# A change to a kernel

A Trainium2 kernel in Tile for eight cores. Each change is traced through the code before it is run; then its result is given, and at the end why.

## The inputs

From the reference program:

~~~python
kernel_name = 'mk_pixart_resid_d1_seqx_r2_bda9a6'
~~~

The reference program's inputs, by name, type and shape, before any split over the cores:

~~~text
x: bfloat16 [4, 1024, 512]
cond_1024: bfloat16 [4, 512]
ctx_1024: bfloat16 [4, 1024, 512]
L0_xcond_q_mu: bfloat16 [1, 1, 512]
L0_xcond_q_logsig: bfloat16 [1, 1, 512]
L0_xcond_lnkv_g: bfloat16 [512]
L0_xcond_lnkv_b: bfloat16 [512]
L0_xcond_lnq_g: bfloat16 [512]
L0_xcond_lnq_b: bfloat16 [512]
L0_xcond_lnm_g: bfloat16 [512]
L0_xcond_lnm_b: bfloat16 [512]
L0_xcond_lnp_g: bfloat16 [512]
L0_xcond_lnp_b: bfloat16 [512]
L0_xcond_wk: bfloat16 [512, 512]
L0_xcond_bk: bfloat16 [512]
L0_xcond_wv: bfloat16 [512, 512]
L0_xcond_bv: bfloat16 [512]
L0_xcond_wq: bfloat16 [512, 512]
L0_xcond_bq: bfloat16 [512]
L0_xcond_wu: bfloat16 [512, 512]
L0_xcond_bu: bfloat16 [512]
L0_xcond_w1: bfloat16 [512, 512]
L0_xcond_b1: bfloat16 [512]
L0_xcond_w2: bfloat16 [512, 512]
L0_xcond_b2: bfloat16 [512]
L0_ffn_w_router: bfloat16 [512]
L0_ffn_W_qkv: bfloat16 [1536, 512]
L0_ffn_W_out: bfloat16 [512, 512]
L0_ffn_g1: bfloat16 [512]
L0_ffn_g2: bfloat16 [512]
L0_ffn_W1: bfloat16 [1365, 512]
L0_ffn_W2: bfloat16 [1365, 512]
L0_ffn_W3: bfloat16 [512, 1365]
~~~

## The kernel

This version passes the check below. Parts that the changes do not touch are left out, as marked.

~~~python
import numpy as np
import ml_dtypes
from concourse import mybir, bass
from concourse.libnrt import TRN2_NUM_CORES_PER_NODE, PhysicalAddress, get_dma_mask_from_physical, logical_to_physical_core_id
from concourse.kernels.custom_comms.operand import DstId, remote_transfer
F32 = mybir.dt.float32
BF = mybir.dt.bfloat16
F16 = mybir.dt.float16
U32 = mybir.dt.uint32
A = mybir.AluOpType
AF = mybir.ActivationFunctionType
AX = mybir.AxisListType.X
# ... lines 13 to 15 left out
SC = float(np.float32(512.0 ** 0.5))
E_LOG = float(14 * np.log(2.0))
VS = float(2.0 ** 14)
EPS_A = 1e-8
# ... lines 20 to 31 left out
def _tables():
    p = np.arange(128)
    cols = []
    tie = []
    for r in range(8):
# ... lines 37 to 39 left out
        for kb in range(4):
            row = b * 1024 + h * 512 + kb * 128 + p
            t[:, 1 + 2 * kb] = row // 64
            t[:, 2 + 2 * kb] = row % 64
        t[0, 9] = 1.0
        t[:, 272:280] = p[:, None] + 128 * np.arange(8)[None, :]
        t[1, 10] = 1.0
# ... lines 47 to 57 stand in the diff
    for arm in tc.SwitchCoreId([mybir.EngineType.Pool], n=NODE):
        lg = arm.logical
        r = lg % 8
        taken = 0
        tr = []
        for src, dst, tgt, n, sem in plan(r):
            pd = logical_to_physical_core_id(lg - r + tgt, arm.node_id_4, trn_type="TRN2")
            free = get_dma_mask_from_physical(arm.pa.phys, pd) & ~taken
            mine = [e for e in range(16) if free >> e & 1][:n]
            assert len(mine) == n
            m = sum(1 << e for e in mine)
            taken |= m
            pa = PhysicalAddress.from_phys(pd)
            tr.append(remote_transfer(dst_ids=[DstId(rid=pa.rid, pnc=pa.pnc)], dma_engine_mask=m,
                                      remote_sem=sem.sem, src=src, dst=dst))
        cc.remote_dma_fused(tr)
        if after is not None and r == 0:
            after()
def kernel(tc, ins, outs):
    nc = tc.nc
    out = outs[0]
    V, S, G, PE = nc.vector, nc.scalar, nc.gpsimd, nc.tensor
    X = {k.replace("L0_xcond_", "").replace("L0_ffn_", "f_"): v for k, v in ins.items()}
    groups = [list(range(8))]
    tcols, ttie = _tables()
    tab = nc.inline_tensor(tcols, name="core_cols")
# ... lines 84 to 95 stand in the diff
        bp = pbm.__enter__()
        pam = tc.sbuf_pool(name="phasea", bufs=1)
        ap = pam.__enter__()
        def C(shape, dt, name):
            return cp.tile(shape, dt, name=name)
        def CA(shape, dt, name):
            return ap.tile(shape, dt, name=name)
        def CB(shape, dt, name):
            return bp.tile(shape, dt, name=name)
        def pa(name="pa"):
# ... lines 106 to 178 stand in the diff
        V.memset(ones16[:], 1.0)
        ones2 = C([2, 128], F16, "ones2")
        V.memset(ones2[:], 1.0)
        onesf = C([128, 128], F32, "onesf")
        V.memset(onesf[:], 1.0)
        id16 = C([128, 128], F16, "id16")
        V.tensor_copy(id16[:], idf[:])
        idb = C([128, 128], BF, "idb")
        V.tensor_copy(idb[:], idf[:])
        PT = psT.tile([128, 2, 4, 128], F16, name="PT")
        ptn = [0]
        def rstd(ve, name):
            rs = sp.tile([128, 1], F32, name="rs" + name, tag="rs")
            G.tensor_tensor(rs[:], ve, mhalf[:, 0:1], op=A.pow)
            return rs
        def bn_ln(src, name):
            st = sp.tile([128, 6], F32, name="st" + name, tag="st")
            V.bn_stats(st[:], src)
            mv = sp.tile([128, 2], F32, name="mv" + name, tag="mv")
            V.bn_aggr(mv[:], st[:])
            ve = sp.tile([128, 1], F32, name="ve" + name, tag="ve")
            V.tensor_scalar(ve[:], mv[:, 1:2], LN_EPS, None, op0=A.add)
            return mv[:, 0:1], rstd(ve[:], name)
        def sq_ln(src, ssum, name, want_var=False):
            nm = sp.tile([128, 2], F32, name="nm" + name, tag="nm")
            V.tensor_scalar(nm[:, 0:1], ssum, -1.0 / 512, None, op0=A.mult)
            ss = sp.tile([128, 1], F32, name="ssq" + name, tag="ssq")
            jk = wp.tile([128, 512], BF, name="jk", tag="jk")
            S.activation(jk[:], src, AF.Square, bias=nm[:, 0:1], accum_out=ss[:])
            ve = sp.tile([128, 1], F32, name="ve" + name, tag="ve")
            V.tensor_scalar(ve[:], ss[:], 1.0 / 512, LN_EPS, op0=A.mult, op1=A.add)
            return nm[:, 0:1], rstd(ve[:], name), ss
        def transpose_to(src16, dst_ap, name, eng):
            k = ptn[0]
            ptn[0] = 1 - k
            for c in range(4):
                PE.transpose(PT[:, k, c, :], src16[:, c * 128:(c + 1) * 128], id16[:])
            if eng == "v":
                V.tensor_copy(dst_ap, PT[:, k])
            else:
                S.copy(dst_ap, PT[:, k])
        zT = [CB([128, 4, 256], F16, "zT%d" % g) for g in range(2)]
        slots = [CB([128, 512], F32, "slots%d" % kb) for kb in range(4)]
        def make_z(kb, ssum, eng):
            nm, rs, _ = sq_ln(slots[kb][:], ssum, "z")
            z = wp.tile([128, 512], F16, name="z", tag="z")
# ... lines 225 to 230 stand in the diff
        colv = C([128, 32], F32, "colv")
        V.tensor_copy(colv[:, 0:nr], pcol[:, 0:nr])
        colb = C([128, 32], BF, "colb")
        V.tensor_copy(colb[:, 0:nr], pcol[:, 0:nr])
        col = {n: colv[:, 4 * i:4 * i + 4] for i, n in enumerate(names)}
        cbf = {n: colb[:, 4 * i:4 * i + 4] for i, n in enumerate(names)}
        M16 = CA([128, 4, 512], F16, "M16")
        N16 = ap.tile([128, 4, 512], F16, name="N16", tag="wkT")
        def fold(dst, lT, r):
            for i in range(4):
                p = pa("fold")
                for c in range(4):
# ... lines 243 to 267 stand in the diff
                PE.matmul(pbk[:, j:j + 1], lhsT=wqT[:, c, j * 128:(j + 1) * 128], rhs=cbf["bk"][:, c:c + 1], start=c == 0, stop=c == 3)
        bK = C([128, 4], F32, "bK")
        V.tensor_copy(bK[:], pbk[:, 0:4])
        KT = CB([128, 4, 1024], F16, "KT")
        Vp = CB([128, 8, 512], F16, "Vp")
# ... lines 273 to 277 left out
                V.tensor_scalar(KT[:, j, q * 512:(q + 1) * 512], p[:], bK[:, j:j + 1], col["lnq_g"][:, j:j + 1], op0=A.add, op1=A.mult)
        els = wp.tile([128, 512], F32, name="els", tag="t")
        S.activation(els[:], q_ls[:], AF.Exp)
        def slot_init(kb):
            mu, rs = bn_ln(xb[:, kb, :], "x")
            t = wp.tile([128, 512], F32, name="t", tag="s1")
            V.scalar_tensor_tensor(t[:], xb[:, kb, :], mu, els[:], op0=A.subtract, op1=A.mult)
            ssum = sp.tile([128, 1], F32, name="ssum", tag="ssum")
            V.scalar_tensor_tensor(slots[kb][:], t[:], rs[:], q_mu[:], op0=A.mult, op1=A.add, accum_out=ssum[:])
            make_z(kb, ssum[:], "s")
        kproj(0)
        slot_init(0)
        slot_init(1)
# ... lines 291 to 296 stand in the diff
            V.tensor_copy(h[:], src)
            l = wp.tile([2, 512], F32, name=name + "_l", tag="s2")
            V.tensor_tensor(l[:], src, h[:], op=A.subtract)
            V.tensor_scalar(l[:], l[:], tcl[0:2, 10:11], None, op0=A.mult)
            V.scalar_tensor_tensor(dst, h[:], tcl[0:2, 9:10], l[:], op0=A.mult, op1=A.add)
        bv2 = CA([128, 4, 2], BF, "bv2")
        V.tensor_copy(bv2[:], cbf["bv"].rearrange("p (c o) -> p c o", o=1).broadcast_to([128, 4, 2]))
# ... lines 304 to 310 left out
        def vproj(nb):
            p = pa("pv")
            for c in range(4):
                PE.matmul(p[:], lhsT=xinT[:, c, nb * 128:(nb + 1) * 128], rhs=N16[:, c, :], start=c == 0, stop=False)
            PE.matmul(p[:], lhsT=ones2[:], rhs=bV[:], start=False, stop=True)
            if nb % 2:
# ... lines 317 to 323 stand in the diff
                PE.matmul(ps2[0:2, :], lhsT=ones16[:], rhs=Vp[:, nb, :], start=nb == 0, stop=nb == 7)
# ... lines 325 to 336 stand in the diff
        pb = psD.tile([128, 8], F32, name="pb", tag="dn")
        for f in range(4):
# ... lines 339 to 346 stand in the diff
                PE.transpose(p12[:, 4 * w_ + c, 0:85], tlA[:, w_, c * 128:(c + 1) * 128], idb[0:85, 0:85])
        V.tensor_copy(w1T[:, :, 1280:1365], p12[:, 0:4, 0:85])
        V.tensor_copy(w2T[:, :, 1280:1365], p12[:, 4:8, 0:85])
# ... lines 350 to 490 stand in the diff
            pcm = tc.sbuf_pool(name="ffnp", bufs=1, side="right")
            fp = pcm.__enter__()
# ... lines 493 to 499 stand in the diff
            g2_r = bc("g2", row("f_g2"))
            hsnd = C([128, 4, 256], F16, "hsnd")
            rsnd = C([128, 1040], F16, "rsnd")
            h16 = C([128, 4, 512], F16, "h16")
            rw16 = C([128, 4, 1024], F16, "rw16")
            bo = C([128, 4, 512], BF, "bo")
            late = []
            for kb in range(4):
                x2 = fq.tile([128, 512], F32, name="x2", tag="x2", bufs=4)
# ... lines 509 to 520 stand in the diff
                V.tensor_tensor(r2[:], rs[:], rs[:], op=A.mult)
                ms = sp.tile([128, 1], F32, name="ms", tag="ms")
                V.scalar_tensor_tensor(ms[:], ss[:], 1.0 / 512, r2[:], op0=A.mult, op1=A.mult)
                ve = sp.tile([128, 1], F32, name="ve1", tag="ve")
                V.tensor_scalar(ve[:], ms[:], RMS_EPS, None, op0=A.add)
# ... lines 526 to 538 stand in the diff
                for kb in range(4):
# ... lines 540 to 549 stand in the diff
            for kb in range(4):
                V.tensor_scalar(P[:, kb, :], tcl[:, 16:272], rk[:, kb:kb + 1], None, op0=A.is_equal)
            hown = C([128, 4, 256], F16, "hown")
            for c2_ in range(2):
                ph = pa("ph")
                for ci in range(2):
                    c = 2 * c2_ + ci
                    for kb in range(4):
                        PE.matmul(ph[:, ci * 256:(ci + 1) * 256], lhsT=h16[:, kb, c * 128:(c + 1) * 128], rhs=P[:, kb, :], start=kb == 0, stop=kb == 3)
                v = ph[:].rearrange("p (c k) -> p c k", c=2)
                cs = slice(2 * c2_, 2 * c2_ + 2)
# ... lines 561 to 567 stand in the diff
                pi = psD.tile([128, 8], F32, name="pi", tag="dn")
                for kb in range(4):
                    PE.matmul(pi[:, 0:2], lhsT=P[:, kb, oth * 128:(oth + 1) * 128], rhs=gid[:, kb, :], start=kb == 0, stop=kb == 3)
                for hf in range(2):
                    pw = pa("pw")
                    for kb in range(4):
                        PE.matmul(pw[:], lhsT=P[:, kb, oth * 128:(oth + 1) * 128], rhs=rw16[:, kb, hf * 512:(hf + 1) * 512], start=kb == 0, stop=kb == 3)
                    if oth:
                        S.copy(rsnd[:, hf * 512:(hf + 1) * 512], pw[:])
                    else:
                        V.tensor_copy(xown[:, hf * 512:(hf + 1) * 512], pw[:])
                if oth:
                    V.tensor_copy(rsnd[:, 1024:1026], pi[:, 0:2])
# ... lines 581 to 588 stand in the diff
            V.tensor_tensor(hT[:], hown[:], hrcv[:], op=A.add)
            QT = C([128, 4, 128], F16, "QT")
            KT2 = C([128, 4, 256], F16, "KT2")
            V2 = C([128, 2, 512], F16, "V2")
            pq = pa("pq")
# ... lines 594 to 614 left out
            for hp_ in range(8):
                j, o = hp_ // 2, (hp_ % 2)
                h0 = 4 * j + 2 * o
# ... lines 618 to 624 stand in the diff
                    pscs.append(psc)
                V.tensor_scalar(nmx[:, h0:h0 + 2], mx[:, h0:h0 + 2], -aT, None, op0=A.mult)
                pe_ = fp.tile([128, 2, 256], F16, name="pexp", tag="pexp", bufs=2)
                for i in range(2):
                    S.activation(pe_[:, i, :], pscs[i][:, 0:256], AF.Exp, bias=nmx[:, h0 + i:h0 + i + 1], scale=aT, accum_out=sm[:, h0 + i:h0 + i + 1])
                k = ptn[0]
                ptn[0] = 1 - k
# ... lines 632 to 645 left out
            gix = C([128, 1], F32, "gix")
# ... lines 647 to 660 left out
            jk = wp.tile([128, 512], BF, name="jk", tag="jk")
# ... lines 662 to 672 left out
            for fb in range(3):
# ... lines 674 to 681 left out
                for a_, b_, n in segs:
                    sl = slice(a_ * 128, b_ * 128)
                    th = wp.tile([128, 512], F32, name="th", tag="t")
                    S.activation(th[0:n, sl], pu[0:n, sl], AF.Tanh, scale=0.5)
                    t2 = wp.tile([128, 512], F32, name="t2", tag="s2")
                    V.scalar_tensor_tensor(t2[0:n, sl], th[0:n, sl], 1.0, pu[0:n, sl], op0=A.add, op1=A.mult)
                    V.tensor_tensor(gT[0:n, 4 * fb + a_:4 * fb + b_, :].rearrange("p f k -> p (f k)"), t2[0:n, sl], pv[0:n, sl], op=A.mult)
            p3o = pa("p3o")
            for f in range(11):
                n = min(128, 1365 - f * 128)
# ... lines 692 to 702 stand in the diff
        of = out.rearrange("b n d -> (b n) d")
        for r in range(8):
# ... lines 705 to 707 stand in the diff
~~~

## The check

Each version is built for the chip and then run in the instruction-level simulator with its race detector on. The run must end, and the outputs must be finite and agree with the reference within bounds. A version can fail by a data race, a semaphore race, a deadlock, NaN or inf, wrong values, a read of memory that it has not written, or a refusal by the build. The simulator fills memory that was never written with NaN and refuses most reads of bytes that still belong to an earlier tile. Tile gives a tile its slot at its first write; tiles of one tag take their slots in the order in which the code first writes them, while other ready work may be reordered; a deadlock over slots is found when the kernel is built.

## Change 1, to the kernel above

~~~diff
--- before.py
+++ after.py
@@ -47,11 +47,11 @@
         t[:, 16:144] = 128 * h + np.arange(128)[None, :]
         t[:, 144:272] = 128 * (1 - h) + np.arange(128)[None, :]
         cols.append(t)
-        q = np.zeros((128, 4, 1024), np.float32)
+        q = np.zeros((128, 5, 512), np.float32)
         for kb in range(4):
             i = kb * 128 + p
-            q[:, kb, :512] = np.where(np.arange(512)[None, :] < i[:, None], -1e-30, 0.0)
-            q[:, kb, 512:] = -1e-30 if h == 1 else 0.0
+            q[:, kb, :] = np.where(np.arange(512)[None, :] < i[:, None], -1e-30, 0.0)
+        q[:, 4] = -1e-30 if h == 1 else 0.0
         tie.append(q)
     return np.stack(cols), np.stack(tie)
 def p2p(tc, cc, plan, after=None):
@@ -84,12 +84,12 @@
     tabt = nc.inline_tensor(ttie.astype(ml_dtypes.bfloat16), name="core_tie")
     ident = nc.inline_tensor(np.eye(128, dtype=np.float32), name="ident_f32")
     trin = nc.inline_tensor(np.where(np.arange(128)[None, :] <= np.arange(128)[:, None], 0.0, NEG).astype(ml_dtypes.bfloat16), name="tri_bf16")
+    zeros = nc.inline_tensor(np.zeros((1, 7 * 2048), ml_dtypes.bfloat16), name="zeros")
     pid = nc.sync.partition_id()
     with tc.sbuf_pool(name="const", bufs=1) as cp, \
          tc.sbuf_pool(name="work", bufs=2) as wp, \
          tc.sbuf_pool(name="small", bufs=4) as sp, \
-         tc.psum_pool(name="psL", bufs=2) as psL, \
-         tc.psum_pool(name="psA", bufs=4) as psA, \
+         tc.psum_pool(name="psA", bufs=6) as psA, \
          tc.psum_pool(name="psT", bufs=1) as psT, \
          tc.psum_pool(name="psD", bufs=1) as psD:
         pbm = tc.sbuf_pool(name="iterp", bufs=1, side="right")
@@ -106,73 +106,64 @@
             return psA.tile([128, 512], F32, name=name, tag="pa")
         def row(n):
             return X[n].rearrange("(o d) -> o d", o=1)
+        cur = [C]
+        def bc(name, src, pool=None):
+            t = (pool or cur[0])([128, 512], BF, "bc_" + name)
+            nc.sync.dma_start(out=t[:], in_=src.broadcast_to([128, 512]))
+            return t
         cb = CA([128, 8, 512], BF, "cb")
-        ctxv = X["ctx_1024"].rearrange("a (k p) d -> p (a k) d", p=128)
-        for q in range(4):
-            nc.scalar.dma_start(out=cb[:, 2 * q:2 * q + 2, :], in_=ctxv[:, 2 * q:2 * q + 2, :])
         wkT = ap.tile([128, 4, 512], BF, name="wkT", tag="wkT")
         wqT = CA([128, 4, 512], BF, "wqT")
         wvT = CA([128, 4, 512], BF, "wvT")
+        wu = CA([128, 4, 512], BF, "wu")
+        xb = C([128, 4, 512], BF, "xb")
         idf = C([128, 128], F32, "idf")
-        nc.sync.dma_start(out=idf[:], in_=ident[:, :])
-        nc.sync.dma_start_transpose(out=wkT[:], in_=X["wk"][:, :])
-        nc.sync.dma_start_transpose(out=wqT[:], in_=X["wq"][:, :])
-        nc.sync.dma_start_transpose(out=wvT[:], in_=X["wv"][:, :])
-        xb = C([128, 4, 512], BF, "xb")
-        nc.scalar.dma_start(out=xb[:], in_=X["x"].rearrange("a (k p) d -> p (a k) d", p=128))
-        wu = CA([128, 4, 512], BF, "wu")
-        nc.scalar.dma_start(out=wu[:], in_=X["wu"].rearrange("(c p) j -> p c j", p=128))
         tcl = C([128, 280], F32, "tcl")
-        nc.scalar.dma_start(out=tcl[:], in_=tab[bass.ds(nc.scalar.partition_id(), 1), :, :].rearrange("o p c -> p (o c)"))
         rows = CA([32, 128], BF, "rows")
-        names = ["lnkv_g", "lnkv_b", "bk", "bv", "lnq_g", "lnm_b", "b1"]
-        for i, n in enumerate(names):
-            nc.gpsimd.dma_start(out=rows[4 * i:4 * i + 4, :], in_=X[n].rearrange("(c p) -> c p", p=128))
-        cur = [C]
-        def bc(name, src, pool=None):
-            t = (pool or cur[0])([128, 512], BF, "bc_" + name)
-            nc.scalar.dma_start(out=t[:], in_=src.broadcast_to([128, 512]))
-            return t
-        q_ls = bc("qls", X["q_logsig"].rearrange("a b d -> (a b) d"), CA)
-        q_mu = bc("qmu", X["q_mu"].rearrange("a b d -> (a b) d"), CA)
+        w1 = CB([128, 4, 512], BF, "w1")
+        w2 = CB([128, 4, 512], BF, "w2")
         bu2 = CA([2, 512], BF, "bu2")
-        nc.scalar.dma_start(out=bu2[:], in_=row("bu").broadcast_to([2, 512]))
         sq_ = C([128, 4, 192], BF, "sq_")
         so_ = C([128, 4, 64], BF, "so_")
         s1_ = C([128, 4, 160], BF, "s1_")
         s2_ = C([128, 4, 160], BF, "s2_")
         s3_ = C([128, 10, 64], BF, "s3_")
+        tlA = wp.tile([85, 2, 512], BF, name="tlA", tag="s2")
+        t3in = C([64, 85], BF, "t3in")
+        mask = C([128, 256], BF, "mask")
+        ctxv = X["ctx_1024"].rearrange("a (k p) d -> p (a k) d", p=128)
+        for q in range(4):
+            nc.scalar.dma_start(out=cb[:, 2 * q:2 * q + 2, :], in_=ctxv[:, 2 * q:2 * q + 2, :])
+        nc.sync.dma_start(out=idf[:], in_=ident[:, :])
+        nc.sync.dma_start_transpose(out=wkT[:], in_=X["wk"][:, :])
+        names = ["lnkv_g", "lnkv_b", "bk", "bv", "lnq_g", "lnm_b", "b1"]
+        for i, n in enumerate(names):
+            nc.sync.dma_start(out=rows[4 * i:4 * i + 4, :], in_=X[n].rearrange("(c p) -> c p", p=128))
+        nc.sync.dma_start_transpose(out=wqT[:], in_=X["wq"][:, :])
+        nc.sync.dma_start(out=xb[:], in_=X["x"].rearrange("a (k p) d -> p (a k) d", p=128))
+        q_ls = bc("qls", X["q_logsig"].rearrange("a b d -> (a b) d"), CA)
+        q_mu = bc("qmu", X["q_mu"].rearrange("a b d -> (a b) d"), CA)
+        nc.sync.dma_start(out=tcl[:], in_=tab[bass.ds(pid, 1), :, :].rearrange("o p c -> p (o c)"))
+        nc.sync.dma_start_transpose(out=wvT[:], in_=X["wv"][:, :])
+        nc.sync.dma_start(out=wu[:], in_=X["wu"].rearrange("(c p) j -> p c j", p=128))
+        nc.sync.dma_start(out=bu2[:], in_=row("bu").broadcast_to([2, 512]))
         nc.sync.dma_start_transpose(out=sq_[:], in_=X["f_W_qkv"][:, :])
         nc.sync.dma_start_transpose(out=so_[:], in_=X["f_W_out"][:, :])
         nc.sync.dma_start_transpose(out=s3_[:], in_=X["f_W3"][:, 0:1280])
         nc.sync.dma_start_transpose(out=s1_[:], in_=X["f_W1"][bass.ds(pid * 160, 160), :])
         nc.sync.dma_start_transpose(out=s2_[:], in_=X["f_W2"][bass.ds(pid * 160, 160), :])
-        w1 = CB([128, 4, 512], BF, "w1")
-        nc.scalar.dma_start(out=w1[:], in_=X["w1"].rearrange("(c p) j -> p c j", p=128))
-        w2 = CB([128, 4, 512], BF, "w2")
-        nc.scalar.dma_start(out=w2[:], in_=X["w2"].rearrange("(c p) j -> p c j", p=128))
+        nc.sync.dma_start(out=w1[:], in_=X["w1"].rearrange("(c p) j -> p c j", p=128))
+        nc.sync.dma_start(out=w2[:], in_=X["w2"].rearrange("(c p) j -> p c j", p=128))
         b2_r = bc("b2", row("b2"), lambda s_, d_, n_: wp.tile(s_, d_, name=n_, tag="jk"))
         cd_r = bc("cond", X["cond_1024"][:, :], lambda s_, d_, n_: wp.tile(s_, d_, name=n_, tag="jk"))
-        c2 = CB([128, 512], F32, "c2")
-        G.tensor_tensor(c2[:], b2_r[:], cd_r[:], op=A.add)
         gm_r = bc("gm", row("lnm_g"))
         lg_r = bc("lnpg", row("lnp_g"))
         lb_r = bc("lnpb", row("lnp_b"))
-        tlA = wp.tile([85, 2, 512], BF, name="tlA", tag="s2")
-        nc.scalar.dma_start(out=tlA[:, 0, :], in_=X["f_W1"][1280:1365, :])
-        nc.scalar.dma_start(out=tlA[:, 1, :], in_=X["f_W2"][1280:1365, :])
-        t3in = CA([64, 85], BF, "t3in")
-        nc.scalar.dma_start(out=t3in[:], in_=X["f_W3"][:, 1280:1365])
-        mask = C([128, 256], BF, "mask")
-        nc.scalar.dma_start(out=mask[:, 0:128], in_=trin[:, :])
-        gat = C([128, 7, 4, 512], BF, "gat")
-        fin = C([128, 8, 512], BF, "fin")
+        nc.sync.dma_start(out=tlA[:, 0, :], in_=X["f_W1"][1280:1365, :])
+        nc.sync.dma_start(out=tlA[:, 1, :], in_=X["f_W2"][1280:1365, :])
+        nc.sync.dma_start(out=t3in[:], in_=X["f_W3"][:, 1280:1365])
+        nc.sync.dma_start(out=mask[:, 0:128], in_=trin[:, :])
         fidx = C([128, 8], F32, "fidx")
-        gv = gat[:].rearrange("p a b c -> p a (b c)").bitcast(F32)
-        for k in range(7):
-            (G if k < 4 else V).memset(gv[:, k], 0.0)
-        V.memset(fin[:].rearrange("p a b -> p (a b)").bitcast(F32), 0.0)
-        V.tensor_copy(fidx[:], tcl[:, 272:280])
         mhalf = C([128, 8], F32, "mhalf")
         V.memset(mhalf[:], -0.5)
         ones16 = C([128, 2], F16, "ones16")
@@ -225,6 +216,8 @@
             V.tensor_scalar(z[:], slots[kb][:], nm, rs[:], op0=A.add, op1=A.mult)
             g, kl = kb // 2, kb % 2
             transpose_to(z, zT[g][:, :, kl * 128:(kl + 1) * 128], "z", eng)
+        warm = sp.tile([128, 1], F32, name="warm", tag="warm")
+        S.activation(warm[:], mhalf[:, 0:1], AF.Exp)
         pcol = psD.tile([128, 32], BF, name="pcol", tag="dn")
         nr = 4 * len(names)
         PE.transpose(pcol[:, 0:nr], rows[0:nr, :], idb[0:nr, 0:nr])
@@ -243,25 +236,26 @@
                     PE.matmul(p[:], lhsT=lT[:, c, i * 128:(i + 1) * 128], rhs=r[:, c, :], start=c == 0, stop=c == 3)
                 S.copy(dst[:, i, :], p[:])
         xinT = CA([128, 4, 1024], F16, "xinT")
-        def ctx_ln(nb):
-            mu, rs = bn_ln(cb[:, nb, :], "c")
-            xz = wp.tile([128, 512], F16, name="xz", tag="z1")
-            V.tensor_scalar(xz[:], cb[:, nb, :], mu, rs[:], op0=A.subtract, op1=A.mult)
-            k = ptn[0]
-            ptn[0] = 1 - k
+        def ctx_ln(pr):
+            xp = psA.tile([128, 4, 2, 128], F16, name="xp", tag="pa")
+            for i in range(2):
+                nb = 2 * pr + i
+                mu, rs = bn_ln(cb[:, nb, :], "c")
+                xz = wp.tile([128, 512], F16, name="xz", tag="z1")
+                V.tensor_scalar(xz[:], cb[:, nb, :], mu, rs[:], op0=A.subtract, op1=A.mult)
+                for c in range(4):
+                    PE.transpose(xp[:, c, i, :], xz[:, c * 128:(c + 1) * 128], id16[:])
             for c in range(4):
-                PE.transpose(PT[:, k, c, :], xz[:, c * 128:(c + 1) * 128], id16[:])
-            for c in range(4):
-                d = xinT[:, c, nb * 128:(nb + 1) * 128]
+                d = xinT[:, c, pr * 256:(pr + 1) * 256].rearrange("p (i t) -> p i t", i=2)
                 if c % 2:
-                    V.tensor_scalar(d, PT[:, k, c, :], col["lnkv_g"][:, c:c + 1], col["lnkv_b"][:, c:c + 1], op0=A.mult, op1=A.add)
+                    V.tensor_scalar(d, xp[:, c], col["lnkv_g"][:, c:c + 1], col["lnkv_b"][:, c:c + 1], op0=A.mult, op1=A.add)
                 else:
-                    S.activation(d, PT[:, k, c, :], AF.Identity, scale=col["lnkv_g"][:, c:c + 1], bias=col["lnkv_b"][:, c:c + 1])
-        for nb in range(4):
-            ctx_ln(nb)
+                    S.activation(d, xp[:, c], AF.Identity, scale=col["lnkv_g"][:, c:c + 1], bias=col["lnkv_b"][:, c:c + 1])
+        for pr in range(2):
+            ctx_ln(pr)
         fold(M16, wkT, wqT)
-        for nb in range(4, 8):
-            ctx_ln(nb)
+        for pr in range(2, 4):
+            ctx_ln(pr)
         pbk = psD.tile([128, 8], F32, name="pbk", tag="dn")
         for j in range(4):
             for c in range(4):
@@ -291,6 +285,134 @@
         kproj(1)
         slot_init(2)
         slot_init(3)
+        SX = [[C([128, 2, 2, 2, 4], F32, "SX%d%d" % (it, q)) for q in range(2)] for it in range(3)]
+        scx = C([128, 2, 4], F32, "scx")
+        hrcv = C([128, 4, 256], F16, "hrcv")
+        rrcv = C([128, 1040], F16, "rrcv")
+        dum = C([128, 2], F32, "dum")
+        V.memset(dum[:], 0.0)
+        E = [CB([128, 8, 256], F16, "E%d" % g) for g in range(2)]
+        z1T = [CB([128, 4, 256], F16, "z1T%d" % g) for g in range(2)]
+        geT = [CB([128, 4, 256], F16, "geT%d" % g) for g in range(2)]
+        epsV = C([2, 512], F16, "epsV")
+        b1f = C([128, 4], F32, "b1f")
+        c2 = CB([128, 512], F32, "c2")
+        t3s = C([85, 64], BF, "t3s")
+        def pair(cc, src, dst, n, k):
+            p2p(tc, cc, lambda r: [(src, dst, r ^ 1, n, cc.sems[k])])
+            cc.wait_inc(cc.sems[k], n, acquire=[dst])
+        def logits(it, g, pr):
+            L = psA.tile([128, 2, 256], F32, name="L", tag="pa")
+            for i in range(2):
+                nb = 2 * pr + i
+                for c in range(4):
+                    PE.matmul(L[:, i, :], lhsT=KT[:, c, nb * 128:(nb + 1) * 128], rhs=zT[g][:, c, :], start=c == 0, stop=c == 3)
+            q, o = pr // 2, 2 * (pr % 2)
+            sx = SX[it][q]
+            V.tensor_reduce(sx[:, 0, g, 0, o:o + 2], L[:], axis=AX, op=A.max)
+            nb_ = sp.tile([128, 2], F32, name="nbias", tag="nbias")
+            V.tensor_scalar(nb_[:], sx[:, 0, g, 0, o:o + 2], -SC, E_LOG, op0=A.mult, op1=A.add)
+            for i in range(2):
+                S.activation(E[g][:, 2 * pr + i, :], L[:, i, :], AF.Exp, bias=nb_[:, i:i + 1], scale=SC, accum_out=sx[:, 0, g, 1, o + i:o + i + 1])
+        def weights(it, q):
+            sx = SX[it][q]
+            m_all = sx[:, :, :, 0, :].rearrange("p a g n -> p (a g) n")
+            s_all = sx[:, :, :, 1, :].rearrange("p a g n -> p (a g) n")
+            M = sp.tile([128, 4], F32, name="M", tag="M")
+            V.tensor_reduce(M[:], sx[:, :, :, 0, :].rearrange("p a g n -> p n (a g)"), axis=AX, op=A.max)
+            d = sp.tile([128, 4, 4], F32, name="d", tag="d")
+            V.tensor_tensor(d[:], m_all, M[:].rearrange("p (o n) -> p o n", o=1).broadcast_to([128, 4, 4]), op=A.subtract)
+            e = sp.tile([128, 4, 4], F32, name="e", tag="e")
+            S.activation(e[:], d[:], AF.Exp, scale=SC)
+            es = sp.tile([128, 4, 4], F32, name="es", tag="es")
+            V.tensor_tensor(es[:], e[:], s_all, op=A.mult)
+            ss = sp.tile([128, 4], F32, name="ss", tag="ss")
+            V.tensor_reduce(ss[:], es[:].rearrange("p s n -> p n s"), axis=AX, op=A.add)
+            rs = sp.tile([128, 4], F32, name="rS", tag="rS")
+            V.reciprocal(rs[:], ss[:])
+            w = sp.tile([128, 2, 4], F32, name="w", tag="w")
+            V.scalar_tensor_tensor(w[:], e[:, 0:2, :], VS, rs[:].rearrange("p (o n) -> p o n", o=1).broadcast_to([128, 2, 4]), op0=A.mult, op1=A.mult)
+            for g in range(2):
+                for i in range(4):
+                    nb = 4 * q + i
+                    V.tensor_scalar(E[g][:, nb, :], E[g][:, nb, :], w[:, g, i:i + 1], None, op0=A.mult)
+        def upd(g, dn):
+            us = [pa("u") for _ in range(2)]
+            for q in range(2):
+                for kl in range(2):
+                    kb = 2 * g + kl
+                    for i in range(4):
+                        nb = 4 * q + i
+                        lh = E[g][:, nb, kl * 128:(kl + 1) * 128]
+                        PE.matmul(us[kl][:], lhsT=lh, rhs=Vp[:, nb, :], start=nb == 0, stop=False)
+                        PE.matmul(dn[:, 2 * kb + q:2 * kb + q + 1], lhsT=lh, rhs=ones16[:, 0:1], start=i == 0, stop=i == 3)
+            for kl in range(2):
+                PE.matmul(us[kl][:], lhsT=ones2[:], rhs=epsV[:], start=False, stop=True)
+            return us
+        def mlp_in(g, us, dn):
+            s1ps = []
+            for kl in range(2):
+                kb = 2 * g + kl
+                dd = sp.tile([128, 1], F32, name="dd", tag="dd")
+                V.tensor_scalar(dd[:], dn[:, 2 * kb:2 * kb + 1], 1024 * EPS_A * VS, None, op0=A.add)
+                dd2 = sp.tile([128, 1], F32, name="dd2", tag="dd2")
+                V.tensor_tensor(dd2[:], dd[:], dn[:, 2 * kb + 1:2 * kb + 2], op=A.add)
+                rd = sp.tile([128, 1], F32, name="rd", tag="rd")
+                V.reciprocal(rd[:], dd2[:])
+                s1 = wp.tile([128, 512], F32, name="s1", tag="s1")
+                ssum = sp.tile([128, 1], F32, name="ssum", tag="ssum")
+                V.scalar_tensor_tensor(s1[:], us[kl][:], rd[:], slots[kb][:], op0=A.mult, op1=A.add, accum_out=ssum[:])
+                nm, rs, _ = sq_ln(s1[:], ssum[:], "s1")
+                tz = wp.tile([128, 512], F32, name="tz", tag="t")
+                V.scalar_tensor_tensor(tz[:], s1[:], nm, gm_r[:], op0=A.add, op1=A.mult)
+                z1 = wp.tile([128, 512], F16, name="z1", tag="z1")
+                V.tensor_scalar(z1[:], tz[:], rs[:], None, op0=A.mult)
+                s1p = bp.tile([128, 512], F32, name="s1p", tag="s1p%d" % kb, bufs=1)
+                G.tensor_tensor(s1p[:], s1[:], c2[:], op=A.add)
+                s1ps.append(s1p)
+                transpose_to(z1, z1T[g][:, :, kl * 128:(kl + 1) * 128], "z1", "s")
+            return s1ps
+        def mlp(it, g, s1ps):
+            for f2 in range(2):
+                hp = psA.tile([128, 2, 256], F32, name="hp", tag="pa")
+                for i in range(2):
+                    f = 2 * f2 + i
+                    for c in range(4):
+                        PE.matmul(hp[:, i, :], lhsT=w1[:, c, f * 128:(f + 1) * 128], rhs=z1T[g][:, c, :], start=c == 0, stop=c == 3)
+                    S.activation(geT[g][:, f, :], hp[:, i, :], AF.Gelu, bias=b1f[:, f:f + 1])
+            for kl in range(2):
+                kb = 2 * g + kl
+                wo = pa("wo")
+                for f in range(4):
+                    PE.matmul(wo[:], lhsT=geT[g][:, f, kl * 128:(kl + 1) * 128], rhs=w2[:, f, :], start=f == 0, stop=f == 3)
+                s2 = wp.tile([128, 512], F32, name="s2", tag="s2")
+                ssum = sp.tile([128, 1], F32, name="ssum", tag="ssum")
+                V.scalar_tensor_tensor(s2[:], wo[:], 1.0, s1ps[kl][:], op0=A.mult, op1=A.add, accum_out=ssum[:])
+                nm, rs, _ = sq_ln(s2[:], ssum[:], "s2")
+                t = wp.tile([128, 512], F32, name="t", tag="t")
+                V.scalar_tensor_tensor(t[:], s2[:], nm, lg_r[:], op0=A.add, op1=A.mult)
+                ssum2 = sp.tile([128, 1], F32, name="ssum2", tag="ssum2")
+                V.scalar_tensor_tensor(slots[kb][:], t[:], rs[:], lb_r[:], op0=A.mult, op1=A.add, accum_out=ssum2[:])
+                if it < 2:
+                    make_z(kb, ssum2[:], "s")
+        def soft(it, cc, base):
+            for pr in range(4):
+                logits(it, 0, pr)
+            for q in range(2):
+                logits(it, 1, 2 * q)
+                logits(it, 1, 2 * q + 1)
+                pair(cc, SX[it][q][:, 0], SX[it][q][:, 1], 4, base + q)
+                weights(it, q)
+        def update(it):
+            dn = psD.tile([128, 8], F32, name="dn", tag="dn")
+            u0 = upd(0, dn)
+            a0 = mlp_in(0, u0, dn)
+            u1 = upd(1, dn)
+            a1 = mlp_in(1, u1, dn)
+            mlp(it, 0, a0)
+            mlp(it, 1, a1)
+        with tc.collective(replica_groups=groups, shared_outs=[t[:] for t in SX[0]], sems=2, alternate_barrier_sems=True) as cc:
+            soft(0, cc, 0)
         fold(N16, wvT, wu)
         def hilo(dst, src, name):
             h = wp.tile([2, 512], F16, name=name + "_h", tag="z")
@@ -317,7 +439,6 @@
                 V.tensor_copy(Vp[:, nb, :], p[:])
             else:
                 S.copy(Vp[:, nb, :], p[:])
-        epsV = C([2, 512], F16, "epsV")
         def eps_rows():
             ps2 = pa("ps2")
             for nb in range(8):
@@ -325,12 +446,6 @@
             ev = wp.tile([2, 512], F32, name="ev", tag="t")
             V.tensor_scalar(ev[:], ps2[0:2, :], VS * EPS_A, None, op0=A.mult)
             hilo(epsV[:], ev[:], "evr")
-        b1f = C([128, 4], F32, "b1f")
-        qkvT = C([128, 4, 1536], BF, "qkvT")
-        woT = C([128, 4, 512], BF, "woT")
-        w1T = C([128, 4, 1376], BF, "w1T")
-        w2T = C([128, 4, 1376], BF, "w2T")
-        w3T = C([128, 11, 512], BF, "w3T")
         for nb in range(8):
             vproj(nb)
         eps_rows()
@@ -339,8 +454,18 @@
             for c in range(4):
                 PE.matmul(pb[:, f:f + 1], lhsT=w1[:, c, f * 128:(f + 1) * 128], rhs=cbf["lnm_b"][:, c:c + 1], start=c == 0, stop=c == 3)
         V.tensor_tensor(b1f[:], pb[:, 0:4], col["b1"], op=A.add)
+        G.tensor_tensor(c2[:], b2_r[:], cd_r[:], op=A.add)
+        pam.__exit__(None, None, None)
+        pgm = tc.sbuf_pool(name="gatp", bufs=1)
+        gp = pgm.__enter__()
+        qkvT = gp.tile([128, 4, 1536], BF, name="qkvT")
+        woT = gp.tile([128, 4, 512], BF, name="woT")
+        w1T = gp.tile([128, 4, 1376], BF, name="w1T")
+        w2T = gp.tile([128, 4, 1376], BF, name="w2T")
+        w3T = gp.tile([128, 11, 512], BF, name="w3T")
+        gat = gp.tile([128, 7, 4, 512], BF, name="gat")
+        fin = gp.tile([128, 8, 512], BF, name="fin")
         V.tensor_scalar(mask[:, 128:256], onesf[:], tcl[:, 0:1], None, op0=A.mult)
-        t3s = C([85, 64], BF, "t3s")
         p12 = psD.tile([128, 8, 88], BF, name="p12", tag="dn")
         for w_ in range(2):
             for c in range(4):
@@ -350,141 +475,20 @@
         p3 = psD.tile([128, 64], BF, name="p3", tag="dn")
         PE.transpose(p3[0:85, :], t3in[:], idb[0:64, 0:64])
         V.tensor_copy(t3s[:], p3[0:85, :])
-        pam.__exit__(None, None, None)
-        pem = tc.sbuf_pool(name="ep", bufs=1)
-        ep = pem.__enter__()
-        SX = [[C([128, 2, 2, 2, 4], F32, "SX%d%d" % (it, q)) for q in range(2)] for it in range(3)]
-        scx = C([128, 2, 4], F32, "scx")
-        hrcv = C([128, 4, 256], F16, "hrcv")
-        rrcv = C([128, 1040], F16, "rrcv")
-        dum = C([128, 2], F32, "dum")
-        V.memset(dum[:], 0.0)
+        nc.sync.dma_start(out=gat[:].rearrange("p a b c -> p (a b c)"), in_=zeros[:, :].broadcast_to([128, 7 * 2048]))
+        nc.sync.dma_start(out=fin[:].rearrange("p a b -> p (a b)"), in_=zeros[:, 0:4096].broadcast_to([128, 4096]))
+        V.tensor_copy(fidx[:], tcl[:, 272:280])
+        update(0)
         ffw = [(qkvT[:], sq_[:]), (woT[:], so_[:]), (w3T[:, 0:10, :], s3_[:]), (w1T[:, :, 0:1280], s1_[:]), (w2T[:, :, 0:1280], s2_[:]),
                (w3T[0:85, 10:11, :], t3s[:].rearrange("p (c i) -> p c i", c=1))]
-        shared = [t[:] for a in SX for t in a] + [t[:] for t in (scx, hrcv, rrcv, gat, fin, fidx, dum, qkvT, woT, w1T, w2T, w3T)]
-        E = [ep.tile([128, 8, 256], F16, name="E%d" % g) for g in range(2)]
-        z1T = [ep.tile([128, 4, 256], F16, name="z1T%d" % g) for g in range(2)]
-        geT = [ep.tile([128, 4, 256], F16, name="geT%d" % g) for g in range(2)]
-        fsum = [0]
-        with tc.collective(replica_groups=groups, shared_outs=shared, sems=12) as cc:
-            def pair(src, dst, n, k):
-                p2p(tc, cc, lambda r: [(src, dst, r ^ 1, n, cc.sems[k])])
-                cc.wait_inc(cc.sems[k], n, acquire=[dst])
-            def ffw_send(ks):
-                for k in ks:
-                    fsum[0] += cc.remote_dma_broadcast_einops(ffw[k][0], ffw[k][1], remote_sem=cc.sems[11], repeat="R p c i -> S p c (R i)")
-            for it in range(3):
-                def logits(g, pr):
-                    L = psL.tile([128, 2, 256], F32, name="L", tag="L")
-                    for i in range(2):
-                        nb = 2 * pr + i
-                        for c in range(4):
-                            PE.matmul(L[:, i, :], lhsT=KT[:, c, nb * 128:(nb + 1) * 128], rhs=zT[g][:, c, :], start=c == 0, stop=c == 3)
-                    q, o = pr // 2, 2 * (pr % 2)
-                    sx = SX[it][q]
-                    V.tensor_reduce(sx[:, 0, g, 0, o:o + 2], L[:], axis=AX, op=A.max)
-                    nb_ = sp.tile([128, 2], F32, name="nbias", tag="nbias")
-                    V.tensor_scalar(nb_[:], sx[:, 0, g, 0, o:o + 2], -SC, E_LOG, op0=A.mult, op1=A.add)
-                    for i in range(2):
-                        S.activation(E[g][:, 2 * pr + i, :], L[:, i, :], AF.Exp, bias=nb_[:, i:i + 1], scale=SC, accum_out=sx[:, 0, g, 1, o + i:o + i + 1])
-                def weights(q):
-                    sx = SX[it][q]
-                    m_all = sx[:, :, :, 0, :].rearrange("p a g n -> p (a g) n")
-                    s_all = sx[:, :, :, 1, :].rearrange("p a g n -> p (a g) n")
-                    M = sp.tile([128, 4], F32, name="M", tag="M")
-                    V.tensor_reduce(M[:], sx[:, :, :, 0, :].rearrange("p a g n -> p n (a g)"), axis=AX, op=A.max)
-                    d = sp.tile([128, 4, 4], F32, name="d", tag="d")
-                    V.tensor_tensor(d[:], m_all, M[:].rearrange("p (o n) -> p o n", o=1).broadcast_to([128, 4, 4]), op=A.subtract)
-                    e = sp.tile([128, 4, 4], F32, name="e", tag="e")
-                    S.activation(e[:], d[:], AF.Exp, scale=SC)
-                    es = sp.tile([128, 4, 4], F32, name="es", tag="es")
-                    V.tensor_tensor(es[:], e[:], s_all, op=A.mult)
-                    ss = sp.tile([128, 4], F32, name="ss", tag="ss")
-                    V.tensor_reduce(ss[:], es[:].rearrange("p s n -> p n s"), axis=AX, op=A.add)
-                    rs = sp.tile([128, 4], F32, name="rS", tag="rS")
-                    V.reciprocal(rs[:], ss[:])
-                    w = sp.tile([128, 2, 4], F32, name="w", tag="w")
-                    V.scalar_tensor_tensor(w[:], e[:, 0:2, :], VS, rs[:].rearrange("p (o n) -> p o n", o=1).broadcast_to([128, 2, 4]), op0=A.mult, op1=A.mult)
-                    for g in range(2):
-                        for i in range(4):
-                            nb = 4 * q + i
-                            V.tensor_scalar(E[g][:, nb, :], E[g][:, nb, :], w[:, g, i:i + 1], None, op0=A.mult)
-                for pr in range(4):
-                    logits(0, pr)
-                for q in range(2):
-                    logits(1, 2 * q)
-                    logits(1, 2 * q + 1)
-                    pair(SX[it][q][:, 0], SX[it][q][:, 1], 4, 2 * it + q)
-                    weights(q)
-                if it == 0:
-                    ffw_send([0, 1, 2, 5, 3, 4])
-                dn = psD.tile([128, 8], F32, name="dn", tag="dn")
-                def upd(g):
-                    us = [pa("u") for _ in range(2)]
-                    for q in range(2):
-                        for kl in range(2):
-                            kb = 2 * g + kl
-                            for i in range(4):
-                                nb = 4 * q + i
-                                lh = E[g][:, nb, kl * 128:(kl + 1) * 128]
-                                PE.matmul(us[kl][:], lhsT=lh, rhs=Vp[:, nb, :], start=nb == 0, stop=False)
-                                PE.matmul(dn[:, 2 * kb + q:2 * kb + q + 1], lhsT=lh, rhs=ones16[:, 0:1], start=i == 0, stop=i == 3)
-                    for kl in range(2):
-                        PE.matmul(us[kl][:], lhsT=ones2[:], rhs=epsV[:], start=False, stop=True)
-                    return us
-                def mlp_in(g, us):
-                    s1ps = []
-                    for kl in range(2):
-                        kb = 2 * g + kl
-                        dd = sp.tile([128, 1], F32, name="dd", tag="dd")
-                        V.tensor_scalar(dd[:], dn[:, 2 * kb:2 * kb + 1], 1024 * EPS_A * VS, None, op0=A.add)
-                        dd2 = sp.tile([128, 1], F32, name="dd2", tag="dd2")
-                        V.tensor_tensor(dd2[:], dd[:], dn[:, 2 * kb + 1:2 * kb + 2], op=A.add)
-                        rd = sp.tile([128, 1], F32, name="rd", tag="rd")
-                        V.reciprocal(rd[:], dd2[:])
-                        s1 = wp.tile([128, 512], F32, name="s1", tag="s1")
-                        ssum = sp.tile([128, 1], F32, name="ssum", tag="ssum")
-                        V.scalar_tensor_tensor(s1[:], us[kl][:], rd[:], slots[kb][:], op0=A.mult, op1=A.add, accum_out=ssum[:])
-                        nm, rs, _ = sq_ln(s1[:], ssum[:], "s1")
-                        tz = wp.tile([128, 512], F32, name="tz", tag="t")
-                        V.scalar_tensor_tensor(tz[:], s1[:], nm, gm_r[:], op0=A.add, op1=A.mult)
-                        z1 = wp.tile([128, 512], F16, name="z1", tag="z1")
-                        V.tensor_scalar(z1[:], tz[:], rs[:], None, op0=A.mult)
-                        s1p = ep.tile([128, 512], F32, name="s1p", tag="s1p%d" % kb, bufs=1)
-                        G.tensor_tensor(s1p[:], s1[:], c2[:], op=A.add)
-                        s1ps.append(s1p)
-                        transpose_to(z1, z1T[g][:, :, kl * 128:(kl + 1) * 128], "z1", "s")
-                    return s1ps
-                def mlp(g, s1ps):
-                    for f2 in range(2):
-                        hp = psL.tile([128, 2, 256], F32, name="hp", tag="L")
-                        for i in range(2):
-                            f = 2 * f2 + i
-                            for c in range(4):
-                                PE.matmul(hp[:, i, :], lhsT=w1[:, c, f * 128:(f + 1) * 128], rhs=z1T[g][:, c, :], start=c == 0, stop=c == 3)
-                            S.activation(geT[g][:, f, :], hp[:, i, :], AF.Gelu, bias=b1f[:, f:f + 1])
-                    for kl in range(2):
-                        kb = 2 * g + kl
-                        wo = pa("wo")
-                        for f in range(4):
-                            PE.matmul(wo[:], lhsT=geT[g][:, f, kl * 128:(kl + 1) * 128], rhs=w2[:, f, :], start=f == 0, stop=f == 3)
-                        s2 = wp.tile([128, 512], F32, name="s2", tag="s2")
-                        ssum = sp.tile([128, 1], F32, name="ssum", tag="ssum")
-                        V.scalar_tensor_tensor(s2[:], wo[:], 1.0, s1ps[kl][:], op0=A.mult, op1=A.add, accum_out=ssum[:])
-                        nm, rs, _ = sq_ln(s2[:], ssum[:], "s2")
-                        t = wp.tile([128, 512], F32, name="t", tag="t")
-                        V.scalar_tensor_tensor(t[:], s2[:], nm, lg_r[:], op0=A.add, op1=A.mult)
-                        ssum2 = sp.tile([128, 1], F32, name="ssum2", tag="ssum2")
-                        V.scalar_tensor_tensor(slots[kb][:], t[:], rs[:], lb_r[:], op0=A.mult, op1=A.add, accum_out=ssum2[:])
-                        if it < 2:
-                            make_z(kb, ssum2[:], "s")
-                u0 = upd(0)
-                a0 = mlp_in(0, u0)
-                u1 = upd(1)
-                a1 = mlp_in(1, u1)
-                mlp(0, a0)
-                mlp(1, a1)
-            pem.__exit__(None, None, None)
+        shared = [t[:] for a in SX[1:] for t in a] + [t[:] for t in (scx, hrcv, rrcv, gat, fin, fidx, dum, qkvT, woT, w1T, w2T, w3T)]
+        with tc.collective(replica_groups=groups, shared_outs=shared, sems=10, alternate_barrier_sems=True) as cc:
+            fsum = 0
+            for k in (0, 1, 2, 5, 3, 4):
+                fsum += cc.remote_dma_broadcast_einops(ffw[k][0], ffw[k][1], remote_sem=cc.sems[9], repeat="R p c i -> S p c (R i)")
+            for it in range(1, 3):
+                soft(it, cc, 2 * it - 2)
+                update(it)
             fpm = tc.sbuf_pool(name="ffnq", bufs=1)
             fq = fpm.__enter__()
             pbm.__exit__(None, None, None)
@@ -493,7 +497,7 @@
             def C(shape, dt, name):
                 return fp.tile(shape, dt, name=name)
             cur[0] = C
-            tie = fq.tile([128, 4, 1024], BF, name="tie")
+            tie = fq.tile([128, 5, 512], BF, name="tie")
             nc.sync.dma_start(out=tie[:], in_=tabt[bass.ds(pid, 1), :, :, :].rearrange("o p k c -> p (o k) c"))
             wr_r = bc("wr", row("f_w_router"))
             g1_r = bc("g1", row("f_g1"))
@@ -509,12 +513,12 @@
                 ssum = sp.tile([128, 1], F32, name="ssum", tag="ssum")
                 V.scalar_tensor_tensor(x2[:], slots[kb][:], 1.0, xb[:, kb, :], op0=A.mult, op1=A.add, accum_out=ssum[:])
                 nm, rs, ss = sq_ln(x2[:], ssum[:], "x2")
-                xl = fq.tile([128, 512], F32, name="xl", tag="xl", bufs=4)
+                xl = fp.tile([128, 512], F32, name="xl", tag="xl", bufs=4)
                 V.tensor_scalar(xl[:], x2[:], nm, rs[:], op0=A.add, op1=A.mult)
                 junk = wp.tile([128, 512], F32, name="junk", tag="t")
                 V.scalar_tensor_tensor(junk[:], xl[:], 1.0, wr_r[:], op0=A.mult, op1=A.mult, accum_out=scx[:, 0, kb:kb + 1])
                 late.append((x2, xl, rs, ss))
-            pair(scx[:, 0], scx[:, 1], 4, 6)
+            pair(cc, scx[:, 0], scx[:, 1], 4, 4)
             for kb in range(4):
                 x2, xl, rs, ss = late[kb]
                 r2 = sp.tile([128, 1], F32, name="r2", tag="r2")
@@ -526,13 +530,14 @@
                 r1 = rstd(ve[:], "r1")
                 V.scalar_tensor_tensor(h16[:, kb, :], xl[:], r1[:], g1_r[:], op0=A.mult, op1=A.mult)
                 S.copy(rw16[:, kb, 0:512], xl[:])
+            for kb in range(4):
+                x2, xl, rs, ss = late[kb]
                 base = x2
                 G.tensor_tensor(base[:], x2[:], xl[:], op=A.add)
                 S.copy(rw16[:, kb, 512:1024], base[:])
                 S.copy(bo[:, kb, :], base[:])
             gid = C([128, 4, 2], F16, "gid")
             V.tensor_copy(gid[:], tcl[:, 1:9].rearrange("p (k a) -> p k a", a=2))
-            srow = C([128, 1024], F32, "srow")
             rkh = C([128, 2, 4], F32, "rkh")
             for hh in range(2):
                 pr_ = pa("prow")
@@ -540,10 +545,9 @@
                     dg = fp.tile([128, 128], F32, name="dg", tag="dg", bufs=2)
                     V.tensor_scalar(dg[:], idf[:], scx[:, hh, kb:kb + 1], None, op0=A.mult)
                     PE.matmul(pr_[:, kb * 128:(kb + 1) * 128], lhsT=onesf[:], rhs=dg[:], start=True, stop=True)
-                S.copy(srow[:, hh * 512:(hh + 1) * 512], pr_[:])
                 for kb in range(4):
-                    junk = fp.tile([128, 512], BF, name="junk2", tag="junk2", bufs=2)
-                    V.scalar_tensor_tensor(junk[:], srow[:, hh * 512:(hh + 1) * 512], scx[:, 0, kb:kb + 1], tie[:, kb, hh * 512:(hh + 1) * 512], op0=A.subtract, op1=A.is_gt, accum_out=rkh[:, hh, kb:kb + 1])
+                    junk = wp.tile([128, 512], BF, name="junk2", tag="jk")
+                    V.scalar_tensor_tensor(junk[:], pr_[:], scx[:, 0, kb:kb + 1], tie[:, 4 if hh else kb, :], op0=A.subtract, op1=A.is_gt, accum_out=rkh[:, hh, kb:kb + 1])
             rk = C([128, 4], F32, "rk")
             V.tensor_tensor(rk[:], rkh[:, 0, :], rkh[:, 1, :], op=A.add)
             P = C([128, 4, 256], F16, "P")
@@ -561,7 +565,7 @@
                 S.copy(hsnd[:, cs, 128:256], v[:, :, 0:128])
                 V.tensor_copy(hsnd[:, cs, 0:128], v[:, :, 128:256])
                 V.tensor_copy(hown[:, cs, :], v)
-            pair(hsnd[:], hrcv[:], 16, 8)
+            pair(cc, hsnd[:], hrcv[:], 16, 5)
             xown = C([128, 1024], F32, "xown")
             iown = C([128, 2], F32, "iown")
             for oth in (1, 0):
@@ -581,8 +585,8 @@
                     V.memset(rsnd[:, 1026:1040], 0.0)
                 else:
                     V.tensor_copy(iown[:], pi[:, 0:2])
-            pair(rsnd[:], rrcv[:], 16, 9)
-            cc.wait_inc(cc.sems[11], fsum[0], acquire=[t[:] for t in (qkvT, woT, w1T, w2T, w3T)])
+            pair(cc, rsnd[:], rrcv[:], 16, 6)
+            cc.wait_inc(cc.sems[9], fsum, acquire=[t[:] for t in (qkvT, woT, w1T, w2T, w3T)])
             p2p(tc, cc, lambda r: [(bo[:], gat[:, r - 1], 0, 8, cc.sems[7])] if r else [(gid[:, 0, :], dum[:].bitcast(F16)[:, 0:2], 0, 8, cc.sems[7])],
                 after=lambda: cc.wait_inc(cc.sems[7], 64, acquire=[gat[:], dum[:]]))
             hT = C([128, 4, 256], F16, "hT")
@@ -618,7 +622,7 @@
                 pscs = []
                 for i in range(2):
                     hh = 2 * o + i
-                    psc = psL.tile([128, 512], F32, name="psc", tag="L") if o == 0 else pa("psc")
+                    psc = pa("psc")
                     PE.matmul(psc[:, 0:256], lhsT=idb[:], rhs=mask[:], start=True, stop=False)
                     PE.matmul(psc[:, 0:256], lhsT=QT[32 * hh:32 * hh + 32, j, :], rhs=KT2[32 * hh:32 * hh + 32, j, :], start=False, stop=True)
                     V.tensor_reduce(mx[:, h0 + i:h0 + i + 1], psc[:, 0:256], axis=AX, op=A.max)
@@ -692,11 +696,11 @@
                 PE.matmul(p3o[:], lhsT=gT[0:n, f, :], rhs=w3T[0:n, f, :], start=f == 0, stop=f == 10)
             fo = wp.tile([128, 512], BF, name="fo", tag="jk")
             V.scalar_tensor_tensor(fo[:], p3o[:], 0.5, ba, op0=A.mult, op1=A.add)
-            p2p(tc, cc, lambda r: [(gix[:], fidx[:, r:r + 1], 0, 4, cc.sems[10]), (fo[:], fin[:, r], 0, 4, cc.sems[10])],
-                after=lambda: cc.wait_inc(cc.sems[10], 64, acquire=[fin[:], fidx[:]]))
+            p2p(tc, cc, lambda r: [(gix[:], fidx[:, r:r + 1], 0, 4, cc.sems[8]), (fo[:], fin[:, r], 0, 4, cc.sems[8])],
+                after=lambda: cc.wait_inc(cc.sems[8], 64, acquire=[fin[:], fidx[:]]))
         for r in range(8):
             b, h = r // 2, r % 2
-            (nc.sync if r % 2 else nc.scalar).dma_start(
+            nc.sync.dma_start(
                 out=out[b, h * 512:(h + 1) * 512, :].rearrange("(k p) d -> p k d", p=128), in_=gat[:, r - 1] if r else bo[:])
         fiu = C([128, 8], U32, "fiu")
         V.tensor_copy(fiu[:], fidx[:])
@@ -705,3 +709,4 @@
             G.indirect_dma_start(out=of, out_offset=bass.IndirectOffsetOnAxis(ap=fiu[:, r:r + 1], axis=0), in_=fin[:, r, :], in_offset=None)
         pcm.__exit__(None, None, None)
         fpm.__exit__(None, None, None)
+        pgm.__exit__(None, None, None)
~~~

### Trace

1. Hunks in order.
 - `_tables`: tie table becomes (128, 5, 512).
 - Pools: `psL` goes, `psA` gets 6 bufs; a DRAM `zeros` row is added.
 - Loads: nearly all move to `nc.sync`. `gat`/`fin` memsets go, and the `c2` add leaves this place.
 - `warm` activation is added.
 - `ctx_ln` works in pairs through a new `xp` in tag "pa".
 - Soft/update helpers move up; `E`, `z1T`, `geT`, `s1p`, `c2` sit in `bp`. A first collective (sems=2) holds `soft(0)`.
 - The `c2` add now follows `eps_rows`. `gatp` opens after `pam` exits, and DMAs zero `gat` and `fin`.
 - The second collective has sems=10, renumbered.
 - Tail: `tie` indexing, `xl` in `fp`, split loop, `srow` removed, `psc` in "pa", stores on sync, and a `pgm` exit.

2. Tie table. Row kb of `q` holds the same-half pattern, and `q[:, 4]` the constant for the other half. The read is `tie[:, 4 if hh else kb, :]`: hh=0, kb=0..3 gives rows 0..3; hh=1 gives row 4 for all four. The old `q[:, kb, 512:]` was equal for every kb, so values are unchanged. `tie` and the DMA source are both 5 × 512 per partition.

3. PSUM banks. Old: 2+4+1+1 = 8. New: 6+1+1 = 8. `xp` is 4·2·128·2 = 2048 bytes, one bank; `L` and `hp` are 2·256·4 = 2048. In `update`, u0 and u1 take four slots, freed by `mlp_in`; `hp` and `wo` follow. In `update` no tile in "pa" needs a later "pa" tile before release, so no slot cycle exists there.

4. `ctx_ln`. For pr=0, i=0 and 1 transpose into `xp[:, c, i, :]`, 128 F16 each, starting at multiples of 256 bytes. The Trainium skill on PSUM states that 2-byte transposes land properly when runs are even and 4-byte aligned; they are. The destination `xinT[:, c, pr*256:(pr+1)*256]` viewed as (i t) matches `xp[:, c]` as [128, 2, 128]. For pr=3 it covers 768..1023. VectorE and ScalarE both read this bank, and Tile orders two engines on one bank.

5. Loads. `rows` moves from gpsimd to sync. HWDGE cannot cast; `rows` is BF. Sibling vectors (`bu`, `b2`, `lnm_g`) already went to BF tiles by scalar DMA, which is HWDGE too, so a differing dtype is not indicated. `tcl` indexes with `pid`, taken on sync and used on sync. `warm` reads `mhalf`, which `V.memset(mhalf[:], -0.5)` writes earlier.

6. Tag "jk" in `wp`, bufs=2. `b2_r` and `cd_r` take both slots at their DMAs. Formerly the `c2` add followed at once. Now it stands after `soft(0)`, while `slot_init(0)` → `make_z` → `sq_ln` first writes a third "jk" tile. Does this lock? That tile needs the release of `b2_r`, which needs `G.tensor_tensor(c2[:], b2_r[:], cd_r[:], op=A.add)`. The add needs only the two loads and `c2`'s own slot in the open pool `bp`. It depends on no further "jk" tile, nor on `rstd` or the exchange. Ready work may be reordered, so it can go on Pool before the blocked `rstd` pow.

7. The obstacle would be the Pool code in between: `tc.SwitchCoreId` in `p2p`. Its payload SX depends on `logits`, thus on `zT`, thus on "jk". Were Pool work fixed behind that block, the chain add → switch → SX → zT → jk → add would be closed. A conditional block is scheduled as one unit that outside instructions cannot interleave with; that does not forbid outside work before it. The unit is unready while SX is unwritten, and the add is ready. The printed lines leave the add free, but the collective's own ordering is not printed. This stays the main risk.

8. Tag "s2": `tlA` keeps one slot until the `p12` transposes. The first `hilo` `l` uses the other, and the second `l` follows its release. `p12` needs `pb` out of "dn", which needs only weights and columns. No cycle.

9. First collective. `soft(0, cc, 0)` uses sems 0 and 1, matching sems=2; n=4 is sent and waited for. `SX[0][q][:, 1]` is acquired by `wait_inc` before `weights` reads it. The second uses 2·it−2+q = 0..3, then 4, 5, 6, then 7 (gather), 8 (final) and 9 (ffw): ten in all. Each has its own meaning. Both collectives ask for alternate barrier sems; barrier internals are not shown.

10. New names. `epsV` is written by `eps_rows` and `b1f` from `pb`, both before `update(0)`. `c2` is written before `mlp_in`. `t3s` is written before the broadcast. `gat` (7·2048 elements) and `fin` (4096) are zeroed by DMA of equal lengths, and `fidx` is copied before the second collective lists them as shared. `w1T[:, :, 1280:1365]` and `w2T` tails are written after `gp` opens. Nothing is read earlier than written.

11. Space. gatp: 12288+4096+11008+11008+11264+28672+8192 = 86528 bytes, formerly in const. `bp` grows by `E` 8192, `z1T` 4096, `geT` 4096, `s1p` 8192 = 24576. `fq` falls to about 5120+8192 = 13312. The old kernel held phasea beside the same const: cb 8192, wkT, wqT, wvT, wu and M16 at 4096 each, xinT 8192, about 4.3 KB of small ones, near 41.2 KB. New peak minus that state is about 24576+13312−41200, roughly −3.3 KB even if `fq` and `bp` are counted together. `fp` gains `xl` 8192 and loses `srow` 4096 and `junk2` 2048, while `fq` loses more. It fits.

12. Tail. `scalar_tensor_tensor` now reads `pr_` in PSUM and `tie` in SBUF: one PSUM tensor, legal, and `rkh` accumulates in F32. "junk2" is 1 KiB in "jk" and rotates. The split loop adds x2+xl in place only after the `h16` and `rw16` reads, with no later reader of the old x2 printed. Pool exits go `pcm`, `fpm`, `pgm`, a proper stack. The output stores precede the indirect scatter to the same DRAM tensor, and Tile tracks that.

13. Weighing: shapes, semaphores, space and first writes hold. The riskiest access is the third "jk" tile behind the late `c2` add; what closes it is that the add depends only on two early loads. If the collective pins Pool order, the build would report a deadlock first. A pass is the more likely forecast.

Verdict before the run: it passes the check (chance of passing: 63 in 100).

### Result

The version passed the check.

## Why change 1 passed

A near version deadlocked:

~~~text
concourse.bass_interp.DeadlockException: Deadlock detected!
Tile p3_1150 (needed by I-1151, InstMatmult from kernel.py::476) is waiting for a slot of tag 'dn' of pool 'psD' (bufs=1); all of that tag's slots are held by p12_1139.
If the tiles on a line above must be live at the same time, raise bufs= for their tag or give some of them another tag.
Core 0, ins I-1127, BassTilePoolBoundary (release boundary of pool phasea) from kernel.py::458 deadlocked waiting for instruction I-1151, InstMatmult from kernel.py::476 to complete in instruction I-1127
[cut]
~~~

From that version to this one:

~~~diff
--- before.py
+++ after.py
@@ -130,5 +130,5 @@
         s3_ = C([128, 10, 64], BF, "s3_")
         tlA = wp.tile([85, 2, 512], BF, name="tlA", tag="s2")
-        t3in = CA([64, 85], BF, "t3in")
+        t3in = C([64, 85], BF, "t3in")
         mask = C([128, 256], BF, "mask")
         ctxv = X["ctx_1024"].rearrange("a (k p) d -> p (a k) d", p=128)
~~~

The tight place is the early `pam.__exit__(None, None, None)`, which now precedes the `p12` and `p3` work. The line that keeps it right is `t3in = C([64, 85], BF, "t3in")`, which puts `t3in` in `const`. The rule, which the message shows for one reader, is that a pool's release boundary waits for the readers of its tiles.

In the near version `t3in` came from `CA`, that is from `phasea`. Its reader, `PE.transpose(p3[0:85, :], t3in[:], idb[0:64, 0:64])`, is I-1151, and the boundary I-1127 waits for it. I-1151 needs the only "dn" slot, which the message says `p12_1139` holds.

The message is cut before the last link. From the code it is likely this: `p12` is freed by the `V.tensor_copy` lines into `w1T` and `w2T`. Those tiles now come from `gatp`, opened after `pam` exits and so over the released space, and their writes wait for I-1127. That closes the loop.

With `t3in` in `const`, the boundary no longer depends on I-1151. `tlA`, read by the `p12` transposes, is in `wp`, so it does not hold the boundary either. In the kernel before the change, `t3in` was safe in `CA` because `pam` exited after the `p3` copy and `w1T` was in `const`.

On a chip. No chip run of this version is shown, and a pass in the simulator leaves that open.

The trace in hindsight. The forecast was right, but no step tested the place that mattered. Step 8 took "dn" only as far as `p12`, and asked what `p12` needs, not what frees it; `p3` and `t3in` were never set against the boundary. Step 10 saw that the `w1T` and `w2T` tails "are written after `gp` opens" and did not follow that back to `p12`. Step 13 is false in "The riskiest access is the third "jk" tile": the near run broke on `t3in`, I-1151 and the `phasea` boundary. For the same reason "This stays the main risk" in step 7 is false. The result settles the late `c2` add of steps 6 and 7, and the space sum of step 11, whose 86528, 24576 and 13312 recount correctly. Step 7 rested on unprinted collective ordering, step 9 left barrier internals open, and step 5 inferred the dtype of the vectors loaded into `rows`.

To carry over. When a pool's exit is moved ahead of code and a new pool is opened in its place, list every later reader of the old pool's tiles. Check that none waits for a slot, such as a one-buffer PSUM tag, whose release needs a write into the new pool.
